# A change to a kernel

A Trainium2 kernel in raw Bass. Each change is traced through the code before it is run; then its result is given, and at the end why.

## The inputs

From the reference program:

~~~python
kernel_name = 'mk_recurrent_d2_jaxref_r8_d5fcc0'
~~~

The reference program's inputs, by name, type and shape:

~~~text
L0_attn_x: float32 [8, 256, 128]
L0_attn_W_in: float32 [256, 128]
L0_attn_W_conv: float32 [128, 1, 4]
L0_attn_b_conv: float32 [128]
L0_attn_W_xproj: float32 [32, 128]
L0_attn_W_dt: float32 [128, 128]
L0_attn_b_dt: float32 [128]
L0_attn_A_log: float32 [128, 16]
L0_attn_ln_gamma: float32 [128]
L0_attn_ln_beta: float32 [128]
L0_attn_W_out: float32 [128, 128]
L0_attn_b_out: float32 [128]
L0_ffn_Wr: float32 [128, 8]
L0_ffn_br: float32 [8]
L0_ffn_ln_g: float32 [128]
L0_ffn_ln_b: float32 [128]
L0_ffn_W1: float32 [8, 128, 512]
L0_ffn_b1: float32 [8, 512]
L0_ffn_W2: float32 [8, 512, 128]
L0_ffn_b2: float32 [8, 128]
L1_attn_in_proj_w: float32 [512, 128]
L1_attn_conv_w: float32 [256, 1, 4]
L1_attn_conv_b: float32 [256]
L1_attn_x_proj_w: float32 [192, 64]
L1_attn_dt_proj_w: float32 [256, 16]
L1_attn_dt_proj_b: float32 [256]
L1_attn_A_log: float32 [256, 16]
L1_attn_Dskip: float32 [256]
L1_attn_out_proj_w: float32 [128, 256]
L1_ffn_w_router: float32 [128, 8]
L1_ffn_w_gating: float32 [128, 8]
L1_ffn_w_gate: float32 [8, 128, 512]
L1_ffn_w_up: float32 [8, 128, 512]
L1_ffn_w_down: float32 [8, 512, 128]
~~~

## The kernel

This version passes the check below. Parts that the changes do not touch are left out, as marked.

~~~python
import concourse.bass as bass
from concourse import mybir
from contextlib import ExitStack
F32 = mybir.dt.float32
F32R = mybir.dt.float32r
ALU = mybir.AluOpType
ACT = mybir.ActivationFunctionType
AXX = mybir.AxisListType.X
B, L, D = 8, 256, 128
NB = 2
T = NB * L
PAIRS = B // NB
TT = T // 128
E, FT = 8, 4
UNITS = E * FT
N = 16
KC = 4
J1 = 2
C1 = J1 * N
Y_BANK, OUT_BANK, HID_BANK, DRIVE_BANK, UP_BANK, DX_BANK, HEAD_BANK = 0, 1, 2, 4, 5, 6, 7
RING = 4
SIX = 6
HIDS = 2
ROWS = 4
# ... lines 25 to 63 left out
CHUNKS1 = [c if c < 8 else c - 1 for c in range(C1)]
# ... lines 65 to 72 left out
PRODS = 2
LAST_GROUPS = [list(range(k, k + 4)) for k in range(0, 28, 4)] + [[28, 29], [30], [31]]
LAST_OF = {c: n for n, group in enumerate(LAST_GROUPS) for c in group}
LAST_SUM_AT = [max(CHUNKS1[group[-1]] + (4 if len(group) > 1 else 3), LATE + 1) for group in LAST_GROUPS]
LAST_Y = [LAST_OF[N * m + N - 1] + 1 for m in range(J1)]
FINISH_Y0 = CHUNKS1[N - 1] + SUM_LAG1 + 1
# ... lines 79 to 84 left out
DVE_LATE0 = {0: "y", 3: "yn1 yn2", 5: "shift", 7: "ynT", 9: "s gated"}
# ... lines 86 to 107 left out
for group in GROUPS0:
    free = range(RING_Y if len(group) == 1 else RING_Y - 1)
    PRODUCT_OF.append(min(free, key=lambda k: max([n for n, at in enumerate(PRODUCT_OF) if at == k], default=-1)))
def added(n):
    return sum(1 for group in GROUPS0[:n + 1] if len(group) > 1)
# ... lines 113 to 117 left out
    earlier = [n for n in range(min(g, PAIRS * N)) if CB_OF[n] == (CB_OF[g] if g < PAIRS * N else g - PAIRS * N)]
    return earlier[-1] if earlier else None
def cb_use(g):
# ... lines 121 to 127 stand in the diff
    return [c for c, at in enumerate(slots) if at == u]
def steps(slots):
    return " ".join(slots.values()).split()
# ... lines 131 to 133 left out
def pair_tail(own, last, s):
    i, u = divmod(s, UNITS)
    found = [(i, name) for name in now(last, u)] if i == PAIRS - 1 else []
    return ([(i - 1, name) for name in now(own, u + UNITS)] if i > 0 else []) + found
# ... lines 138 to 148 left out
    at, bank = STREAM.index(item), stream_bank(item)
    earlier = [k for k in items if stream_bank(k) == bank and STREAM.index(k) < at]
    return earlier[-1] if earlier else None
def added_last(c):
    return sum(1 for group in LAST_GROUPS for k in group[1:] if k < c)
def mixture_bank(i):
    return OUT_BANK if i == PAIRS - 1 else HEAD_BANK
# ... lines 156 to 160 left out
def freed(k, pair):
# ... lines 162 to 166 left out
    return max(n for n in range(UNITS) if PLACE[n] == PLACE[k]) + 1 - UNITS
class Signal:
    def __init__(self, sem, per0, per1, start):
        self.sem, self.per0, self.per1, self.start = sem, per0, per1, start
    def at0(self, i, n):
        return i * self.per0 + n + self.start
    def at1(self, i, n):
        return i * self.per1 + n + self.start + PAIRS * self.per0
class Chain:
    def __init__(self, eng, sem):
        self.eng, self.sem, self.n = eng, sem, 0
    def __call__(self, ins):
        self.n += 1
        ins.then_inc(self.sem, 1)
        self.eng.wait_ge(self.sem, self.n)
def build(nc, x, out, x1, crow, cwrow, sorted_in, sorted_out, w):
    ctx = ExitStack()
    with ctx:
        sb = lambda name, shape, dt=F32: ctx.enter_context(nc.sbuf_tensor(name, shape, dt))
# ... lines 186 to 188 left out
        def sig(name, per0=1, per1=1, start=1):
            signals.append(Signal(ctx.enter_context(nc.semaphore(name)), per0, per1, start))
            return signals[-1]
        bank = [ctx.enter_context(nc.psum_tensor(f"bank{k}", [128, 512], F32)) for k in range(8)]
# ... lines 193 to 199 left out
        ident, vec0, vec1, w_in0, w_r0, w_dt0, w_row0 = (part[n] for n in ("ident", "vec0", "vec1", "w_in0", "w_r0", "w_dt0", "w_row0"))
# ... lines 201 to 203 left out
        wh = sb("wh", [128, E, FT * 128], F32R)
        wl = sb("wl", [128, E, FT * 128], F32R)
        wd = sb("wd", [128, UNITS, D])
        wu = sb("wu", [128, E, FT * 128])
        xw = sb("xw", [128, 2, T])
        stage = xw
        negA0, negA1 = sb("negA0", [128, N]), sb("negA1", [128, J1 * N])
        half, ones = sb("half", [128, TT]), sb("ones", [128, 1])
# ... lines 212 to 217 stand in the diff
        def xn_tile(k):
            at = KC - 1 + 128 * (k % (L // 128))
            return XNP[:, k // (L // 128), at:at + 128]
# ... lines 221 to 251 left out
        CB = sb("CB", [128, ROWS, 2, T])
        decay, state = sb("decay", [128, SIX, T]), sb("state", [128, RING, T])
        drive = bank[DRIVE_BANK][:, :]
        product = sb("product", [128, PRODS + 1, T])
        addend = product[:, PRODS, :]
        xd, szm = sb("xd", [128, J1, T]), sb("szm", [128, J1, T])
        cwb = sb("cwb", [128, CWR, T])
        sg, hid = sb("sg", [128, SIX, T]), sb("hid", [128, 2, T])
# ... lines 260 to 276 left out
        xr, so = sb("xr", [128, TT, D]), sb("so", [128, TT, D])
        yn = so
        yfT = sb("yfT", [128, T])
        g = tg = tiles(yfT[:, :])
        no_first = product[:, 0, 0:NT * E]
# ... lines 282 to 289 left out
        zero_ready, zero_in = sig("zero_ready", start=0), sig("zero_in", start=0)
# ... lines 291 to 301 left out
        setup_act, setup_dve = sig("setup_act", start=0), sig("setup_dve", start=0)
        dve_step, pool_step, act_step = (ctx.enter_context(nc.semaphore(n)) for n in ("dve_step", "pool_step", "act_step"))
        x_in, r_in, x_out = sig("x_in", 0, 16, 0), sig("r_in", 16, 16, 0), sig("x_out", 16, 16, 0)
        rows_out = [sig("rows_out0", 32, 32), sig("rows_out1", 0, 32)]
        cb_in = [sig(f"cb_in{k}", 0, 32 * (C1 // ROWS), 0) for k in range(ROWS)]
# ... lines 307 to 313 left out
        head_read = sig("head_read", len(BANK0), len(BANK1))
# ... lines 315 to 319 left out
        xh_ready, xl_ready, xr_ready = sig("xh_ready", 0, 1), sig("xl_ready", 0, 1), sig("xr_ready", 0, 1)
        delta_ready, dx_ready = sig("delta_ready", 1, J1), sig("dx_ready", 1, J1)
        kept_ready = sig("kept_ready", 0, 1)
# ... lines 323 to 329 stand in the diff
        yfT_ready, yf_ps, tg_ready, g_ready = sig("yfT_ready", 0, 1), sig("yf_ps", 0, 1), sig("tg_ready"), sig("g_ready", 1, 1, 2)
        yT_ready, y_ps, yn_ready, ynT_ps, ynT_ready = sig("yT_ready", 1, J1), sig("y_ps", 1, 0), sig("yn_ready", 1, 0), sig("ynT_ps", 1, 0), sig("ynT_ready", 1, 0)
        tshift_ready = sig("tshift_ready", 1, 0, 0)
        tvar_ready, trstd_ready = sig("tvar_ready", 1, 0), sig("trstd_ready", 1, 0)
        yz_ready = sig("yz_ready", 0, J1)
        s_ps, s_read, gated, out_ready = sig("s_ps"), sig("s_read", 1, 0), sig("gated"), sig("out_ready")
# ... lines 336 to 338 left out
        def so_tile(i):
            return tiles(wu[:, i, :]) if i < 2 else so[:, :, :]
        def tail_bank(i):
            return bank[Y_BANK if i == PAIRS - 1 else UP_BANK]
        def cb_pair(g):
            k = CB_OF[g]
            return CB[:, k, :, :] if k < ROWS else cwb[:, :, :] if k == ROWS else szm[:, :, :]
# ... lines 346 to 357 left out
        def in1(i):
            return lambda signal, n: signal.at1(i, n)
        def extra_bank(j, name):
            return bank[BANK_OF10[name] if first_pair(j) else stream_bank(name)][:, :]
        def head_bank(j, name):
            return bank[BANK_OF10[name] if first_pair(j) else HEAD_BANK]
# ... lines 364 to 372 left out
        def _(sp):
# ... lines 374 to 380 left out
            def load_wd(e):
                sp.dma_start(wd[:, FT * e:FT * e + FT, :], w["Wd"][e].rearrange("(f p) d -> p f d", p=128)).then_inc(wd_in[e].sem, 16)
# ... lines 383 to 388 left out
            def load_cb0(g):
                if g % N == 0:
                    sp.wait_ge(rows_out[0].sem, rows_out[0].at0(g // N, 32))
                if cb_before(g) is not None:
                    sp.wait_ge(state_used.sem, state_used.at0(0, cb_before(g) + 1))
                src = crow[(g // N) % 2, 0, g % N:g % N + 1, :, :].rearrange("n k t -> n (k t)")
                sp.dma_start(cb_pair(g).rearrange("p k t -> p (k t)"), src.to_broadcast((128, 2 * T))).then_inc(cb0_in[CB_OF[g]].sem, 16)
            def load_cb1(j, c):
                if c % N == 0:
                    sp.wait_ge(rows_out[c // N].sem, rows_out[c // N].at1(j, 32))
                if j == 0 and c < ROWS:
                    sp.wait_ge(state_used.sem, state_used.at0(0, cb_before(PAIRS * N + c) + 1))
                else:
                    sp.wait_ge(state_used.sem, state_used.at1(j, c - ROWS + 1))
                m, n = c // N, c % N
                for h in range(2):
                    src = crow[j % 2, m, N * h + n:N * h + n + 1, :, :].rearrange("n k t -> n (k t)")
                    dst = CB[64 * h:64 * h + 64, c % ROWS, :, :].rearrange("p k t -> p (k t)")
                    sp.dma_start(dst, src.to_broadcast((64, 2 * T))).then_inc(cb_in[c % ROWS].sem, 16)
            def send_rows(j, layer, m):
                sp.wait_ge(*(use0(head_read, j, "row") if layer == 0 else use1(head_read, j, f"row{m}")))
# ... lines 410 to 424 left out
            def load_cw(j, e):
                if j == 0 and e == 0:
                    sp.wait_ge(state_used.sem, state_used.at0(0, max(g for g in range(PAIRS * N) if CB_OF[g] == ROWS) + 1))
# ... lines 428 to 433 left out
            def send_cw(j):
                sp.wait_ge(*use1(head_read, j, "cwT"))
                sp.dma_start(cwrow[j % 2, :, :], cwT[:, :]).then_inc(cw_out.sem, 16)
            def send_out(i, layer):
                at = out_ready.at0 if layer == 0 else out_ready.at1
                sp.wait_ge(out_ready.sem, at(i, 1))
                sp.dma_start(tokens(x1 if layer == 0 else out, i), so_tile(i) if layer == 0 else so[:, :, :]).then_inc(x_out.sem, 16)
            def load_residual(i, layer):
                at = out_ready.at0 if layer == 0 else out_ready.at1
                sp.wait_ge(out_ready.sem, at(i, 0))
                sp.dma_start(xr[:, :, :], tokens(x if layer == 0 else x1, i)).then_inc(r_in.sem, 16)
# ... lines 445 to 450 left out
            sp.wait_ge(zero_ready.sem, zero_ready.at0(0, 1))
# ... lines 452 to 537 left out
        def _(dve):
            v = nc.vector
            step = Chain(dve, dve_step)
            def split_low(e):
                dve.wait_ge(wh_ready.sem, wh_ready.at0(0, e + 1))
                v.tensor_tensor(wl[:, e, :], stage[:, e % 2, :], wh[:, e, :].bitcast(F32), ALU.subtract).then_inc(wl_ready.sem, 1)
# ... lines 544 to 601 left out
            def route_slots():
                dve.wait_ge(rank_ps.sem, rank_ps.at0(0, 1))
                dve.wait_ge(setup_dve.sem, setup_dve.at0(0, SETUP_DVE))
# ... lines 605 to 623 left out
                v.tensor_scalar(rows_of[:, :], owner_f[:, :], r_lane, None, ALU.add).then_inc(rows_of_ready.sem, 1)
            def tap(m, k, col, ready):
                cv = by_batch(conv[:, m, :])
                ins = v.scalar_tensor_tensor(out=cv, in0=xpad[:, m, :, k:k + L], scalar=col("conv", KC * m + k),
# ... lines 628 to 630 left out
                else:
                    ins.then_inc(ready.sem, 1)
# ... lines 633 to 636 left out
            def head0(name, j):
# ... lines 638 to 641 left out
                if name == "xs":
                    dve.wait_ge(th_ready.sem, th_ready.at0(j, 1))
                    dve.wait_ge(dx_ready.sem, dx_ready.at0(j, 0))
                    v.scalar_tensor_tensor(out=xs[:, 0, :], in0=th[:, :], scalar=1.0, in1=conv[:, 0, :],
                                           op0=ALU.add, op1=ALU.mult).then_inc(xs_ready.sem, 1)
                if name == "zx":
                    dve.wait_ge(*use0(head_ps, j, "z"))
                    dve.wait_ge(xs_ready.sem, xs_ready.at0(j, 1))
                    v.tensor_tensor(xs[:, 1, :], xs[:, 0, :], bank[HEAD_BANK][:, :], ALU.mult).then_inc(head_read.sem, 1)
# ... lines 651 to 654 left out
            def form_delta(at, k, m, tiles_, decayed):
# ... lines 656 to 658 left out
                v.tensor_tensor(delta[:, k, :], sp_x[:, m, :], sp_l[:, m, :], ALU.add).then_inc(delta_ready.sem, 1)
# ... lines 660 to 663 left out
            def drive0(g):
                dve.wait_ge(dx_ready.sem, dx_ready.at0(g // N, 1))
                cb_ready(dve, g)
                dve.wait_ge(state_ready.sem, state_ready.at0(0, g))
                v.tensor_tensor(drive, dx, cb_pair(g)[:, 1, :], ALU.mult).then_inc(drive_ready.sem, 1)
            def scan0(g):
                dve.wait_ge(decay_ready.sem, decay_ready.at0(0, g + 1))
                dve.wait_ge(drive_ready.sem, drive_ready.at0(0, g + 1))
                if g >= RING:
                    dve.wait_ge(state_used.sem, state_used.at0(0, g - RING + 1))
                v.tensor_tensor_scan(state[:, g % RING, :], place0(g), drive, 0.0, ALU.mult, ALU.add).then_inc(state_ready.sem, 1)
            def multiply0(g):
                dve.wait_ge(state_ready.sem, state_ready.at0(0, g + 1))
# ... lines 677 to 679 left out
                v.tensor_tensor(product[:, PRODUCT_OF[n], :], state[:, g % RING, :], cb_pair(g)[:, 0, :], ALU.mult).then_inc(state_used.sem, 1)
            def form_drive(at, c, m, tiles_):
                dve.wait_ge(dx_ready.sem, at(dx_ready, m + 1))
                dve.wait_ge(cb_in[c % ROWS].sem, at(cb_in[c % ROWS], (16 if tiles_ == 1 else 32) * (c // ROWS + 1)))
                dve.wait_ge(state_ready.sem, at(state_ready, c))
                v.tensor_tensor(drive, dx, CB[:, c % ROWS, 1, :], ALU.mult).then_inc(drive_ready.sem, 1)
            def scan(at, c):
                dve.wait_ge(decay_ready.sem, at(decay_ready, c + 1))
                dve.wait_ge(drive_ready.sem, at(drive_ready, c + 1))
                dve.wait_ge(state_used.sem, at(state_used, max(c - RING + 1, 0)))
                v.tensor_tensor_scan(state[:, c % RING, :], decay[:, PLACE[c], :], drive, 0.0,
                                     ALU.mult, ALU.add).then_inc(state_ready.sem, 1)
            def tail(i, name):
                if name == "y":
                    dve.wait_ge(summed.sem, summed.at0(0, SUMMED_BY[i]))
                    v.tensor_tensor(yT[:, 0, :], x_tile(i), bank[Y_BANK][:, :], ALU.add).then_inc(yT_ready.sem, 1)
# ... lines 696 to 700 left out
                if name == "ynT":
                    dve.wait_ge(ynT_ps.sem, ynT_ps.at0(i, 1))
                    v.tensor_scalar(ynT, tail_bank(i)[:, :], col0("gam"), col0("bet"), ALU.mult, ALU.add).then_inc(ynT_ready.sem, 1)
# ... lines 704 to 714 left out
            def gate0(i):
                dve.wait_ge(tg_ready.sem, tg_ready.at0(i, 1))
                v.scalar_tensor_tensor(out=tg[:, :, :], in0=tg[:, :, :], scalar=1.0, in1=got, op0=ALU.add, op1=ALU.mult).then_inc(g_ready.sem, 1)
            def gated0(i):
                dve.wait_ge(g_ready.sem, g_ready.at0(i, 1))
# ... lines 720 to 724 left out
                last.then_inc(gated.sem, 1)
# ... lines 726 to 749 left out
            def head1(name, j):
# ... lines 751 to 761 left out
                if name == "lmax":
                    dve.wait_ge(*use1(head_ps, j, "logits"))
                    lps = bank[HEAD_BANK][:, 0:2 * TT * E].rearrange("p (k e) -> p k e", e=E)
                    step(v.tensor_reduce(lmax[:, :], lps, AXX, ALU.max))
                    v.tensor_tensor(lg[:, :, :], lps, over_e(lmax[:, :]), ALU.subtract).then_inc(head_read.sem, 1)
                if name == "soft1":
                    dve.wait_ge(lexp_ready.sem, lexp_ready.at1(j, 1))
                    step(v.tensor_reduce(lsum[:, :], lexp[:, :, :], AXX, ALU.add))
                    step(v.reciprocal(linv[:, :], lsum[:, :]))
                    step(v.tensor_tensor(lexp[:, :, :], lexp[:, :, :], over_e(linv[:, :]), ALU.mult))
                if name == "soft2":
                    step(v.tensor_tensor(cw[:, :, :], lexp[:, 0:TT, :], lexp[:, TT:, :], ALU.mult))
                    step(v.tensor_reduce(lsum[:, 0:TT], cw[:, :, :], AXX, ALU.add))
                    step(v.tensor_scalar(lsum[:, 0:TT], lsum[:, 0:TT], 1e-9, None, ALU.add))
# ... lines 776 to 784 left out
            def low1(i):
                dve.wait_ge(xh_ready.sem, xh_ready.at1(i, 1))
                src = by_batch(bank[HEAD_BANK][:, :]) if first_pair(i) else XNT
                v.tensor_tensor(by_batch(XL[:, :]), src, by_batch(XH[:, :].bitcast(F32)), ALU.subtract).then_inc(xl_ready.sem, 1)
            def finish_hidden(i, u):
                dve.wait_ge(up_ps.sem, up_ps.at1(i, u + 1))
# ... lines 791 to 796 stand in the diff
                    dve.wait_ge(summed.sem, summed.at0(0, len(GROUPS0) + LAST_Y[m]))
                    v.tensor_tensor(yT[:, m, :], xd[:, m, :], bank[HEAD_BANK][:, :], ALU.add).then_inc(yT_ready.sem, 1)
                else:
                    dve.wait_ge(group_ready.sem, group_ready.at1(i, m + 1))
                    v.tensor_tensor(yT[:, m, :], xd[:, m, :], product[:, m, :], ALU.add).then_inc(yT_ready.sem, 1)
# ... lines 802 to 805 left out
            def slot1(i, u, head=None, j=None, late=None):
                at = in1(i)
                if late and late is not first_late:
                    late(u)
                for k, c in enumerate(now(CHUNKS1, u - 1)):
# ... lines 811 to 815 left out
                if u == 0:
                    form_dx(at, 0, 0, 0, 0)
                    for c in now(CHUNKS1, u):
                        form_drive(at, c, 0, J1)
                if u > 0:
                    for c in now(CHUNKS1, u)[:1]:
                        if c == N:
                            form_dx(at, 1, 1, 1, N)
# ... lines 824 to 829 stand in the diff
                    for name in now(DVE1, u):
                        head1(name, i + 1)
            def late1(i, u):
                if u < 2:
                    finish_hidden(i, UNITS - 2 + u)
                if u == 3:
                    finish_y(i, 1)
                if u == 5:
                    dve.wait_ge(tg_ready.sem, tg_ready.at1(i, 1))
                    v.scalar_tensor_tensor(out=g[:, :, :], in0=tg[:, :, :], scalar=1.0, in1=tiles(bank[mixture_bank(i)][:, :]),
                                           op0=ALU.add, op1=ALU.mult).then_inc(g_ready.sem, 1)
                if u == 5:
                    dve.wait_ge(g_ready.sem, g_ready.at1(i, 1))
# ... lines 843 to 848 stand in the diff
            v.memset(ones[:, :], 1.0).then_inc(setup_dve.sem, 1)
            v.memset(ones128[:, :], 1.0).then_inc(setup_dve.sem, 1)
            step(v.memset(top_row[:, :], 0.0))
            v.memset(top_row[0:1, :], 1.0).then_inc(setup_dve.sem, 1)
            step(v.memset(no_first, 1.0))
# ... lines 854 to 859 stand in the diff
            first_stats(1)
            first_norm(0)
            dve.wait_ge(setup_act.sem, setup_act.at0(0, 1))
            v.tensor_scalar(negA0[:, :], negA0[:, :], -1.0, None, ALU.mult).then_inc(setup_dve.sem, 1)
            v.tensor_scalar(negA1[:, :], negA1[:, :], -1.0, None, ALU.mult).then_inc(setup_dve.sem, 1)
            v.tensor_scalar(vec0[:, 0:KC + 1], vec0[:, 0:KC + 1], 0.5, None, ALU.mult).then_inc(setup_dve.sem, 1)
            dve.wait_ge(setup_dve.sem, setup_dve.at0(0, SETUP_DVE))
# ... lines 867 to 888 left out
            for s in range(PAIRS * UNITS):
# ... lines 890 to 892 left out
            for i in range(PAIRS - 1):
                for u in range(LATE if i else FIRST_LATE, UNITS):
# ... lines 895 to 897 left out
            for u in range(LATE, UNITS):
# ... lines 899 to 902 left out
        def _(pool):
# ... lines 904 to 930 left out
            def fetch(i):
# ... lines 932 to 934 left out
                else:
                    pool.wait_ge(g_ready.sem, g_ready.at0(i, 0))
# ... lines 937 to 951 left out
            def multiply1(i, c):
                if i == PAIRS - 1:
                    multiply_last(c)
                    return
                at = in1(i)
                m, k = divmod(c, N)
                pool.wait_ge(state_ready.sem, at(state_ready, c + 1))
                pool.wait_ge(cb_in[c % ROWS].sem, at(cb_in[c % ROWS], 32 * (c // ROWS + 1)))
                cs = CB[:, c % ROWS, 0, :]
                if k == 0:
                    if i == 0:
                        pool.wait_ge(summed.sem, summed.at0(0, len(GROUPS0)))
                    else:
                        pool.wait_ge(yT_ready.sem, yT_ready.at1(i - 1, m + 1))
                    p.tensor_tensor(product[:, m, :], state[:, c % RING, :], cs, ALU.mult).then_inc(state_used.sem, 1)
                else:
                    pool.wait_ge(group_ready.sem, at(group_ready, m))
                    p.tensor_tensor(addend, state[:, c % RING, :], cs, ALU.mult).then_inc(state_used.sem, 1)
                    pool.wait_ge(state_used.sem, at(state_used, c + 1))
                    ins = p.tensor_tensor(product[:, m, :], product[:, m, :], addend, ALU.add)
                    if k == N - 1:
                        ins.then_inc(group_ready.sem, 1)
                    else:
                        step(ins)
            def multiply_last(c):
                i = PAIRS - 1
                pool.wait_ge(state_ready.sem, state_ready.at1(i, c + 1))
                pool.wait_ge(cb_in[c % ROWS].sem, cb_in[c % ROWS].at1(i, 32 * (c // ROWS + 1)))
                cs = CB[:, c % ROWS, 0, :]
                n = LAST_OF[c]
                group, here = LAST_GROUPS[n], product[:, n % PRODS, :]
                if c == group[0]:
                    if n < PRODS:
                        pool.wait_ge(yT_ready.sem, yT_ready.at1(i - 1, n + 1))
                    else:
                        pool.wait_ge(summed.sem, summed.at0(0, len(GROUPS0) + n - PRODS + 1))
                    p.tensor_tensor(here, state[:, c % RING, :], cs, ALU.mult).then_inc(state_used.sem, 1)
                else:
                    if n > 0 or c > 1:
                        pool.wait_ge(last_ready.sem, last_ready.at0(0, added_last(c)))
                    else:
                        pool.wait_ge(group_ready.sem, group_ready.at1(i, 0))
                    p.tensor_tensor(addend, state[:, c % RING, :], cs, ALU.mult).then_inc(state_used.sem, 1)
                    pool.wait_ge(state_used.sem, state_used.at1(i, c + 1))
                    p.tensor_tensor(here, here, addend, ALU.add).then_inc(last_ready.sem, 1)
            def multiply0(g):
                pool.wait_ge(state_ready.sem, state_ready.at0(0, g + 1))
# ... lines 999 to 1002 left out
                if g == GROUPS0[n][0]:
                    if product_before(n, PRODUCT_OF[n]):
                        pool.wait_ge(summed.sem, summed.at0(0, product_before(n, PRODUCT_OF[n])))
                    if len(GROUPS0[n]) > 1 and product_before(n, PRODS):
                        pool.wait_ge(summed.sem, summed.at0(0, product_before(n, PRODS)))
                    if PRODUCT_OF[n] == PRODS and added(n):
                        pool.wait_ge(product_ready.sem, product_ready.at0(0, added(n)))
                    p.tensor_tensor(here, state[:, g % RING, :], cs, ALU.mult).then_inc(state_used.sem, 1)
                else:
                    if added(n - 1):
                        pool.wait_ge(product_ready.sem, product_ready.at0(0, added(n - 1)))
                    p.tensor_tensor(addend, state[:, g % RING, :], cs, ALU.mult).then_inc(state_used.sem, 1)
                    pool.wait_ge(state_used.sem, state_used.at0(0, g + 1))
                    ins = p.tensor_tensor(here, here, addend, ALU.add)
                    if g == GROUPS0[n][-1]:
                        ins.then_inc(product_ready.sem, 1)
# ... lines 1019 to 1028 left out
            def slot0(s):
                i, u = divmod(s, UNITS)
# ... lines 1031 to 1045 left out
            def add_residual(tile, at):
                pool.wait_ge(gated.sem, at(gated, 1))
                pool.wait_ge(r_in.sem, at(r_in, 16))
                p.tensor_tensor(tile, tile, xr[:, :, :], ALU.add).then_inc(out_ready.sem, 1)
# ... lines 1050 to 1055 left out
            def weigh_tokens(i, e):
                if e == 0 and first_pair(i):
                    pool.wait_ge(*use1(head_read, i, "xnT"))
# ... lines 1059 to 1066 left out
            def slot1(i, u, head=None, j=None, late=None):
                if u == 0 and late is first_late:
                    pool.wait_ge(wl_ready.sem, wl_ready.at0(0, E))
                    weigh_tokens(i, 0)
# ... lines 1071 to 1077 stand in the diff
                if u == LATE + 2:
                    pool.wait_ge(sp_l_ready.sem, at(sp_l_ready, 1))
                    pool.wait_ge(sp_x_ready.sem, at(sp_x_ready, J1))
                    pool.wait_ge(decay_ready.sem, at(decay_ready, 0))
                    pool.wait_ge(delta_ready.sem, at(delta_ready, 1))
                    p.tensor_tensor(delta[:, 1, :], sp_x[:, 1, :], sp_l[:, 1, :], ALU.add).then_inc(delta_ready.sem, 1)
# ... lines 1084 to 1089 left out
                if i + 1 < PAIRS:
                    if u == XW_SLOT:
                        weigh_tokens(i + 1, 0)
# ... lines 1093 to 1099 stand in the diff
            first_root(1)
            first_root(2)
            first_root(3)
# ... lines 1103 to 1108 left out
            for s in range(PAIRS * UNITS):
# ... lines 1110 to 1112 left out
            for i in range(PAIRS - 1):
                for u in range(LATE if i else FIRST_LATE, UNITS):
# ... lines 1115 to 1117 left out
            for u in range(LATE, UNITS):
# ... lines 1119 to 1122 left out
        def _(act):
            a = nc.scalar
            step = Chain(act, act_step)
            hb = bank[HEAD_BANK]
            def split_high(e):
                act.wait_ge(stage_in[e].sem, stage_in[e].at0(0, 16))
                a.activation(wh[:, e, :], stage[:, e % 2, :], ACT.Copy).then_inc(wh_ready.sem, 1)
# ... lines 1130 to 1147 left out
            def softplus(src, m, bdt, at_x, at_delta, at_l):
# ... lines 1149 to 1151 left out
                a.activation(sp_x[:, m, :], src[:, :], ACT.Relu, bias=bdt).then_inc(head_read.sem, 1)
# ... lines 1153 to 1155 left out
            def head0(name, j):
                if name == "xin":
                    act.wait_ge(*use0(head_ps, j, "xin"))
                    a.activation(xpad[:, 0, :, KC - 1:], by_batch(hb[:, :]), ACT.Copy).then_inc(head_read.sem, 1)
# ... lines 1160 to 1171 left out
                if name == "row":
                    act.wait_ge(*use0(head_ps, j, "row"))
                    act.wait_ge(rows_out[0].sem, rows_out[0].at0(j, 0))
                    a.activation(rows[:, 0, :], hb[0:96, :], ACT.Copy).then_inc(head_read.sem, 1)
            def head1(name, j):
# ... lines 1177 to 1184 left out
                if name == "xnT":
# ... lines 1186 to 1190 left out
                    a.activation(XNT, by_batch(hb[:, :]), ACT.Copy).then_inc(head_read.sem, 1)
                if name in ("xs0", "xs1"):
# ... lines 1193 to 1195 left out
                    a.activation(xs[:, m, :], extra_bank(j, f"xi{m}"), ACT.Silu, bias=col1("bconv", m)).then_inc(head_read.sem, 1)
# ... lines 1197 to 1200 left out
                if name == "lexp":
                    act.wait_ge(*use1(head_read, j, "logits"))
                    a.activation(lexp[:, 0:TT, :], lg[:, 0:TT, :], ACT.Exp)
                    a.activation(lexp[:, TT:, :], lg[:, TT:, :], ACT.Exp, scale=1.0 / GATE_TEMP).then_inc(lexp_ready.sem, 1)
                if name in ("sz0", "sz1"):
                    act.wait_ge(*use1(head_ps, j, f"z{m}"))
                    act.wait_ge(kept_ready.sem, kept_ready.at1(j, 0))
                    a.activation(sz[:, m, :], extra_bank(j, f"z{m}"), ACT.Silu).then_inc(head_read.sem, 1)
                if name == "cwT":
                    act.wait_ge(*use1(head_ps, j, "cwT"))
                    act.wait_ge(cw_out.sem, cw_out.at1(j, 0))
                    a.activation(cwT[:, :], head_bank(j, "cwT")[0:E, :], ACT.Copy).then_inc(head_read.sem, 1)
                if name in ("row0", "row1"):
                    act.wait_ge(*use1(head_ps, j, name))
                    act.wait_ge(rows_out[m].sem, rows_out[m].at1(j, 0))
                    a.activation(rows[:, m, :], head_bank(j, name)[0:96, :], ACT.Copy).then_inc(head_read.sem, 1)
# ... lines 1217 to 1229 left out
            def hand_over1(i):
                act.wait_ge(*use1(head_read, i, "xnT"))
                act.wait_ge(hid_ps.sem, hid_ps.at1(i, 0))
                a.activation(by_batch(XH[:, :]), XNT, ACT.Copy).then_inc(xh_ready.sem, 1)
            def keep(i):
                act.wait_ge(*use1(head_read, i, "xi1"))
# ... lines 1236 to 1238 left out
                act.wait_ge(*use1(head_read, i, "z1"))
                act.wait_ge(yz_ready.sem, yz_ready.at1(i, 0))
                a.activation(szm[:, :, :], sz[:, :, :], ACT.Copy, scale=0.5).then_inc(kept_ready.sem, 1)
            def exponential(at, c, m, negA, free):
                act.wait_ge(delta_ready.sem, at(delta_ready, m + 1))
                act.wait_ge(state_ready.sem, at(state_ready, free))
                a.activation(by_batch(decay[:, PLACE[c], :])[:, :, 1:], by_batch(delta[:, m, :])[:, :, 1:], ACT.Exp,
                             scale=negA[:, c:c + 1]).then_inc(decay_ready.sem, 1)
            def decay0(g):
                act.wait_ge(delta_ready.sem, delta_ready.at0(g // N, 1))
                if g >= SIX:
                    act.wait_ge(state_ready.sem, state_ready.at0(0, g - SIX + 1))
# ... lines 1251 to 1266 left out
            def take_out(b):
# ... lines 1268 to 1270 left out
                a.activation(blk_out[:, b % 2, :, :], bank[OUT_BANK][:, 0:BLOCK].rearrange("p (k d) -> p k d", k=2), ACT.Copy).then_inc(blk_out_ready.sem, 1)
            def tanh0(i):
                act.wait_ge(got_in.sem, got_in.at0(i, 16 * TT))
                act.wait_ge(hp_ready.sem, hp_ready.at0(0, 1))
                act.wait_ge(gated.sem, gated.at0(i, 0))
# ... lines 1276 to 1312 left out
            def late0(i, u):
                for name in now(ACT_LATE0, u):
                    tail(i, name)
                if u == 2:
                    head1("xr", 0)
# ... lines 1318 to 1321 left out
            def slot1(i, u, head=None, j=None, late=None):
                e = u // FT
                if u == 0 and late is first_late:
                    act.wait_ge(g_ready.sem, g_ready.at0(PAIRS, 0))
# ... lines 1326 to 1336 left out
                elif late:
                    late(u)
                if u == (LATE if i else FIRST_LATE):
                    keep(i)
                if i + 1 < PAIRS:
# ... lines 1342 to 1352 stand in the diff
            a.activation(negA0[:, :], vec0[:, V0["alog"]:V0["alog"] + N], ACT.Exp)
            a.activation(negA1[:, :], vec1[:, V1["alog"]:V1["alog"] + J1 * N], ACT.Exp).then_inc(setup_act.sem, 1)
            first_norm(0)
            copy_x(0)
            first_norm(1)
            act.wait_ge(setup_dve.sem, setup_dve.at0(0, SETUP_DVE))
# ... lines 1359 to 1372 left out
            for s in range(PAIRS * UNITS):
# ... lines 1374 to 1376 left out
            for i in range(PAIRS - 1):
                for u in range(LATE if i else FIRST_LATE, UNITS):
# ... lines 1379 to 1381 left out
            for u in range(LATE, UNITS):
# ... lines 1383 to 1386 left out
        def _(pe):
            t = nc.tensor
            hb = bank[HEAD_BANK]
            def transposes(dst, src, done):
                for k in range(TT):
                    last = t.transpose(dst[:, 128 * k:128 * k + 128], src(k), ident[:, :])
# ... lines 1393 to 1411 left out
            def head0(name, j):
                pe.wait_ge(head_read.sem, head_read.at0(j, BANK0.index(name)))
# ... lines 1414 to 1452 left out
            def head_free(j, name):
# ... lines 1454 to 1459 left out
                pe.wait_ge(head_read.sem, head_read.at1(j, order.index(same[-1]) + 1 if same else 0))
# ... lines 1461 to 1468 left out
            def project(j, name, taps):
                m = int(name[2])
                dst = extra_bank(j, name[:3])
                for k in taps:
                    w_k = w_cv[:, k, :] if k < KC - 1 else w_in1[:, 0:J1 * 128]
                    ins = t.matmul(by_batch(dst), w_k[:, 128 * m:128 * m + 128], XNP[:, :, k:k + L], start=(k == 0), stop=(k == KC - 1))
                if KC - 1 in taps:
                    ins.then_inc(head_ps.sem, 1)
            def head1(name, j):
# ... lines 1478 to 1484 left out
                if name == "xnT":
                    if not first_pair(j):
                        pe.wait_ge(g_ready.sem, g_ready.at1(j, -1))
                    pe.wait_ge(xn_ready.sem, xn_ready.at1(j, 1))
                    transposes(hb, lambda k: xn[:, k, :], head_ps)
                if name in ("xi0", "xi0a"):
                    pe.wait_ge(*use1(head_read, j, "xnT"))
# ... lines 1492 to 1510 left out
                if name == "cwT":
                    pe.wait_ge(choice_ready.sem, choice_ready.at1(j, 1))
                    for k in range(TT):
                        last = t.transpose(head_bank(j, name)[0:E, 128 * k:128 * k + 128], cw[:, k, :], ident[:, :])
                    last.then_inc(head_ps.sem, 1)
                m = int(name[-1]) if name[-1] in "01" else 0
                if name in ("row0", "row1"):
                    pe.wait_ge(*use1(head_read, j, f"xi{m}"))
                    head_product(head_bank(j, name)[0:96, :], w_row1[:, 96 * m:96 * m + 96], xs[:, m, :])
                if name in ("dt0", "dt1"):
                    pe.wait_ge(*use1(head_read, j, f"row{m}"))
                    head_product(head_bank(j, name)[:, :], w_dt1[32:64, 128 * m:128 * m + 128], rows[32:64, m, :])
            def three_passes(dst, e, f, stop):
                ws = slice(128 * f, 128 * f + 128)
                t.matmul(dst, wh[:, e, ws], XH[:, :], start=True, stop=False)
                t.matmul(dst, wh[:, e, ws], XL[:, :], start=False, stop=False)
                return t.matmul(dst, wl[:, e, ws], XH[:, :], start=False, stop=stop)
            def sum_product(n):
                group = GROUPS0[n]
                i, c = divmod(group[0], N)
                if c == 0:
                    pe.wait_ge(yT_ready.sem, yT_ready.at0(i, 0))
                if len(group) == 1:
                    pe.wait_ge(state_used.sem, state_used.at0(0, group[0] + 1))
                else:
                    pe.wait_ge(product_ready.sem, product_ready.at0(0, added(n)))
                t.matmul(bank[Y_BANK][:, :], ident[:, :], product[:, PRODUCT_OF[n], :], start=(c == 0), stop=(group[-1] % N == N - 1)).then_inc(summed.sem, 1)
            def sum_last(n):
                group = LAST_GROUPS[n]
                if n == 0:
                    pe.wait_ge(g_ready.sem, g_ready.at1(PAIRS - 1, 0))
# ... lines 1542 to 1552 stand in the diff
                if u == 0:
                    pe.wait_ge(xl_ready.sem, xl_ready.at1(i, 1))
                    if first_pair(i):
                        pe.wait_ge(*use1(head_read, 0, "cwT"))
# ... lines 1557 to 1559 left out
                if before is None:
                    pe.wait_ge(silu_ready.sem, silu_ready.at1(i, u + 1 - HIDS))
                elif isinstance(before, int):
                    pe.wait_ge(silu_ready.sem, silu_ready.at1(i, before + 1))
                else:
                    pe.wait_ge(*use1(head_read, i + 1, before))
# ... lines 1566 to 1584 left out
            def slot0(s):
                i, u = divmod(s, UNITS)
# ... lines 1587 to 1600 left out
            def transpose_mixture(i, at, last_read):
                pe.wait_ge(yfT_ready.sem, at(yfT_ready, 1))
                pe.wait_ge(head_read.sem, last_read)
                transposes(bank[mixture_bank(i)], lambda k: yfT[:, 128 * k:128 * k + 128], yf_ps)
# ... lines 1605 to 1607 left out
            def up1(i, u):
# ... lines 1609 to 1614 left out
                if up_before(i, u) is None:
# ... lines 1616 to 1618 left out
                if u == (LATE if i else FIRST_LATE):
                    pe.wait_ge(s_read.sem, s_read.at1(i, 0))
                    pe.wait_ge(gated.sem, gated.at1(i, 0))
                t.matmul(bank[up_bank(i, u)][:, :], wu[:, e, 128 * f:128 * f + 128], xw[:, e % 2, :], start=True, stop=True).then_inc(up_ps.sem, 1)
            def down1(i, u):
                if u == 0:
                    if i == 0:
                        pe.wait_ge(head_read.sem, head_read.at1(1, 0))
                    pe.wait_ge(yfT_ready.sem, yfT_ready.at1(i, 0))
# ... lines 1628 to 1634 stand in the diff
                    late(u)
                more = i + 1 < PAIRS
                if u % FT == 0:
                    for k in range(1 if more and u // FT in EXTRA else 2, FT):
                        gate1(i, u + k)
                if u % FT == FT - 1 and u + 1 < UNITS:
# ... lines 1641 to 1652 left out
                if u == UNITS - 1 and more:
# ... lines 1654 to 1661 left out
            def late1(i, u):
                if u == 0:
                    up1(i, UNITS - 1)
                if u < LAG1:
                    down1(i, UNITS - LAG1 + u)
# ... lines 1667 to 1674 stand in the diff
                    for k in range(TT):
                        for m in range(J1):
                            last = t.matmul(bank[Y_BANK][:, 128 * k:128 * k + 128], yT[:, m, 128 * k:128 * k + 128], w_out1[:, m, :],
# ... lines 1678 to 1680 left out
            pe.wait_ge(setup_dve.sem, setup_dve.at0(0, SETUP_DVE - 3))
# ... lines 1682 to 1695 left out
            for s in range(PAIRS * UNITS):
# ... lines 1697 to 1699 left out
            for i in range(PAIRS - 1):
                for u in range(LATE if i else FIRST_LATE, UNITS):
# ... lines 1702 to 1704 left out
            for u in range(LATE, UNITS):
# ... lines 1706 to 1780 left out
~~~

## The check

Each version is built for the chip and then run in the instruction-level simulator with its race detector on. The run must end, and the outputs must be finite and agree with the reference within bounds. A version can fail by a data race, a semaphore race, a deadlock, NaN or inf, wrong values, a read of memory that it has not written, or a refusal by the build. The simulator fills memory that was never written with NaN and refuses most reads of bytes that still belong to an earlier tile.

## Change 1, to the kernel above

~~~diff
--- before.py
+++ after.py
@@ -121,7 +121,7 @@
     return CB_OF[:g + 1].count(CB_OF[g])
 EARLY = dict(ident=128, vec0=V0_COLS, w_in0=2 * D, w_r0=E, w_dt0=D, w_row0=96, vec1=V1_COLS)
 LATER = dict(w_out0=D, w_in1=2 * J1 * 128, w_r1=2 * E, w_row1=J1 * 96, w_out1=J1 * D)
-SETUP_DVE = 16
+SETUP_DVE = 17
 def now(slots, u):
     if isinstance(slots, dict):
         return slots.get(u, "").split()
@@ -212,6 +212,7 @@
         ones128, top_row = sb("ones128", [128, 128]), sb("top_row", [128, 128])
         warm = sb("warm", [128, 1])
         idle = sb("idle", [128, 1])
+        nought = sb("nought", [32, 128], F32R)
         xt, xn = sb("xt", [128, TT, D]), sb("xn", [128, TT, D])
         XNP = sb("XNP", [128, NB, KC - 1 + L])
         XNT = XNP[:, :, KC - 1:]
@@ -323,7 +324,7 @@
         drive_ready, decay_ready = sig("drive_ready", N, C1), sig("decay_ready", N, C1)
         state_ready, state_used = sig("state_ready", N, C1), sig("state_used", N, C1)
         product_ready = sig("product_ready", 0, 0)
-        last_ready = sig("last_ready", 0, 0, 0)
+        last_ready, end_ready = sig("last_ready", 0, 0, 0), sig("end_ready", start=0)
         group_ready, summed = sig("group_ready", 0, J1), sig("summed", 0, 0)
         hid_ps, hid_ready, down_done = sig("hid_ps", 0, UNITS), sig("hid_ready", 0, UNITS, 2), sig("down_done", 0, UNITS, 2)
         xw_ready, silu_ready, up_ps = sig("xw_ready", 0, E), sig("silu_ready", 0, UNITS, 2), sig("up_ps", 0, UNITS, FT + 1)
@@ -791,6 +792,11 @@
                 dve.wait_ge(silu_ready.sem, silu_ready.at1(i, u + 1))
                 dve.wait_ge(down_done.sem, down_done.at1(i, u - 1))
                 v.tensor_tensor(hid[:, u % 2, :], sg[:, PLACE[u], :], bank[up_bank(i, u)][:, :], ALU.mult).then_inc(hid_ready.sem, 1)
+            def multiply_end():
+                i, c = PAIRS - 1, C1 - 1
+                dve.wait_ge(state_ready.sem, state_ready.at1(i, c + 1))
+                dve.wait_ge(last_ready.sem, last_ready.at0(0, added_last(c)))
+                v.tensor_tensor(addend, state[:, c % RING, :], CB[:, c % ROWS, 0, :], ALU.mult).then_inc(end_ready.sem, 1)
             def finish_y(i, m):
                 dve.wait_ge(kept_ready.sem, kept_ready.at1(i, 1))
                 if i == PAIRS - 1:
@@ -824,6 +830,8 @@
                         form_drive(at, c, c // N, J1)
                 if late is first_late:
                     late(u)
+                if i == PAIRS - 1 and CHUNKS1[C1 - 1] == u - 1:
+                    multiply_end()
                 if u == FINISH_Y0:
                     finish_y(i, 0)
                 if i + 1 < PAIRS:
@@ -843,6 +851,10 @@
                     dve.wait_ge(s_ps.sem, s_ps.at1(i, 1))
                     dve.wait_ge(x_out.sem, x_out.at1(i, 0))
                     v.tensor_tensor(so[:, :, :], g[:, :, :], tiles(bank[Y_BANK][:, :]), ALU.mult).then_inc(gated.sem, 1)
+                    if i == PAIRS - 1:
+                        dve.wait_ge(gated.sem, gated.at1(i, 1))
+                        dve.wait_ge(r_in.sem, r_in.at1(i, 16))
+                        v.tensor_tensor(so[:, :, :], so[:, :, :], xr[:, :, :], ALU.add).then_inc(out_ready.sem, 1)
             first_late = lambda u: late0(PAIRS - 1, u)
             v.memset(half[:, :], -0.5).then_inc(setup_dve.sem, 1)
             v.memset(yfT[:, :], 0.0).then_inc(zero_ready.sem, 1)
@@ -854,6 +866,8 @@
             v.memset(no_first.rearrange("p (e k) -> p e k", e=E)[:, :, 0:1], 0.0).then_inc(setup_dve.sem, 1)
             v.memset(xpad[:, :, :, 0:KC - 1].rearrange("p j b l -> p (j b) l"), 0.0).then_inc(setup_dve.sem, 1)
             v.memset(XNP[:, :, 0:KC - 1], 0.0).then_inc(setup_dve.sem, 1)
+            dve.wait_ge(zero_ready.sem, zero_ready.at0(0, 1))
+            v.tensor_copy(nought[:, :], yfT[0:32, 0:128]).then_inc(setup_dve.sem, 1)
             for k in range(SIX):
                 v.memset(by_batch(decay[:, k, :])[:, :, 0:1], 0.0).then_inc(setup_dve.sem, 1)
             first_stats(0)
@@ -1071,7 +1085,8 @@
                 if u == 0:
                     weigh_tokens(i, 1)
                 for c in now(CHUNKS1, u - 1):
-                    multiply1(i, c)
+                    if i < PAIRS - 1 or c < C1 - 1:
+                        multiply1(i, c)
                 if u > 0 and late:
                     late(u)
                 at = in1(i)
@@ -1093,7 +1108,7 @@
                     for name in now(POOL1, u):
                         head1(name, i + 1)
             def late1(i, u):
-                if u == 5:
+                if u == 5 and i < PAIRS - 1:
                     add_residual(so[:, :, :], in1(i))
             first_late = lambda u: late0(PAIRS - 1, u)
             first_root(0)
@@ -1342,11 +1357,16 @@
                     for name in now(ACT1, u):
                         head1(name, i + 1)
             def late1(i, u):
-                if u == 2:
+                if u == 2 and i < PAIRS - 1:
                     act.wait_ge(down_done.sem, down_done.at1(i, UNITS))
                     a.activation(yfT[:, :], bank[OUT_BANK][:, :], ACT.Copy).then_inc(yfT_ready.sem, 1)
                 if u == 4:
-                    act.wait_ge(yf_ps.sem, yf_ps.at1(i, 1))
+                    if i < PAIRS - 1:
+                        act.wait_ge(yf_ps.sem, yf_ps.at1(i, 1))
+                    else:
+                        act.wait_ge(down_done.sem, down_done.at1(i, UNITS))
+                        act.wait_ge(yfT_ready.sem, yfT_ready.at1(i, 0))
+                        act.wait_ge(g_ready.sem, g_ready.at1(i, 0))
                     a.activation(tg[:, :, :], tiles(bank[mixture_bank(i)][:, :]), ACT.Tanh, scale=0.5).then_inc(tg_ready.sem, 1)
             first_late = lambda u: late0(PAIRS - 1, u)
             act.wait_ge(early_in.sem, early_in.at0(0, 16))
@@ -1542,11 +1562,13 @@
                     pe.wait_ge(head_read.sem, head_read.at1(PAIRS, 0))
                 if n == LAST_Y[0]:
                     pe.wait_ge(yT_ready.sem, yT_ready.at1(PAIRS - 1, 1))
-                if len(group) == 1:
+                if group[-1] == C1 - 1:
+                    pe.wait_ge(end_ready.sem, end_ready.at0(0, 1))
+                elif len(group) == 1:
                     pe.wait_ge(state_used.sem, state_used.at1(PAIRS - 1, group[0] + 1))
                 else:
                     pe.wait_ge(last_ready.sem, last_ready.at0(0, added_last(group[-1] + 1)))
-                t.matmul(bank[HEAD_BANK][:, :], ident[:, :], product[:, n % PRODS, :], start=(n in (0, LAST_Y[0])),
+                t.matmul(bank[HEAD_BANK][:, :], ident[:, :], product[:, PRODS if n == len(LAST_GROUPS) - 1 else n % PRODS, :], start=(n in (0, LAST_Y[0])),
                          stop=(n + 1 in LAST_Y)).then_inc(summed.sem, 1)
             def gate1(i, u):
                 e, f = u // FT, u % FT
@@ -1628,7 +1650,14 @@
                 if u % FT == 0:
                     pe.wait_ge(wd_in[u // FT].sem, wd_in[u // FT].at0(0, 16))
                 pe.wait_ge(hid_ready.sem, hid_ready.at1(i, u + 1))
-                ins = t.matmul(bank[OUT_BANK][:, :], wd[:, u, :], hid[:, u % 2, :], start=(u == 0), stop=(u == UNITS - 1))
+                if i == PAIRS - 1:
+                    if u == 0:
+                        t.matmul(bank[OUT_BANK][:, :], nought[:, :], wh[0:32, 0, :], start=True, stop=False)
+                    for k in range(TT):
+                        ins = t.matmul(bank[OUT_BANK][:, 128 * k:128 * k + 128], hid[:, u % 2, 128 * k:128 * k + 128], wd[:, u, :],
+                                       start=False, stop=(u == UNITS - 1 and k == TT - 1))
+                else:
+                    ins = t.matmul(bank[OUT_BANK][:, :], wd[:, u, :], hid[:, u % 2, :], start=(u == 0), stop=(u == UNITS - 1))
                 ins.then_inc(down_done.sem, 1)
             def slot1(i, u, head=None, j=None, late=None):
                 if u == 0 and late:
@@ -1667,8 +1696,8 @@
                 if i == PAIRS - 1:
                     for n in now(LAST_SUM_AT, UNITS + u):
                         sum_last(n)
-                if u == 3:
-                    transpose_mixture(i, in1(i), head_read.at1(PAIRS, 0) if i is PAIRS - 1 else head_read.at1(i + 2, 0))
+                if u == 3 and i < PAIRS - 1:
+                    transpose_mixture(i, in1(i), head_read.at1(i + 2, 0))
                 if u == 4:
                     pe.wait_ge(yz_ready.sem, yz_ready.at1(i, J1))
                     pe.wait_ge(hid_ready.sem, hid_ready.at1(i, UNITS + (SPARED - 1 if i + 1 < PAIRS else 0)))
~~~

### Trace

1. Hunks in order:
 - `SETUP_DVE` goes 16 to 17.
 - New SBUF `nought` [32,128] F32R.
 - New semaphore `end_ready`, start 0.
 - DVE gains `multiply_end` (writes `addend`, i.e. `product[:, 2, :]`), called when `CHUNKS1[31] == u - 1` in the last pair.
 - DVE late1 adds the last residual into `so` and increments `out_ready`.
 - DVE setup fills `nought` from `yfT`.
 - Pool skips chunk 31 and the residual of the last pair.
 - ACT skips the `yfT` copy there, and its tanh takes new waits.
 - PE `sum_last(9)` waits `end_ready` and reads slot 2.
 - PE `down1` in pair 3 writes [token, d] blocks of OUT_BANK after a zero matmul.
 - PE drops `transpose_mixture(3)`.

2. Setup count. Increments on `setup_dve`: half, ones, ones128, top_row, no_first, xpad, XNP make 7; six decay memsets make 13; negA0, negA1, vec0 make 16. The copy to `nought` is the eighth, so the total is 17, matching the constant. PE waits `SETUP_DVE - 3` = 14 = 7 + 1 + 6, still everything before the three scalings, with `nought` among them.

3. Source of `nought`. `yfT` is memset to 0.0 with `zero_ready`, and DVE waits `zero_ready.at0(0,1)` = 1 before the copy. This matters, since the Trainium skill's Vector engine page says same-engine order alone does not make a read-after-write safe. Could ACT overwrite `yfT` before the copy reads it? ACT waits for all 17 before its main loop, so no. The SP zero DMA only reads `yfT`.

4. Zero matmul operands. Stationary is `nought[:, :]` (K=32, M=128), moving is `wh[0:32, 0, :]` (K=32, N=512), both F32R, both from partition 0. The output is 128x512 fp32, one bank. `wh` comes from an ACT Copy of weights and earlier gate matmuls read it, so it is finite and written. The product is 0 everywhere.

5. Accumulation. Would four column blocks in one bank clear each other? Only the zero matmul has `start=True`. The PSUM page of the skill says it clears the bank's bits, overwrites, and sets them on its columns, here all 512 on all four quadrants. Every later block at columns 0, 128, 256, 384 has `start=False` and adds. For u=0, block 0 becomes 0 + product; for u=15 each block adds; at u=31, k=3 carries stop. Blocks 0 to 2 have no stop of their own, but stop has no effect on data.

6. Shapes and values. `hid[:, u % 2, 128k:128k+128]` is [f, token] and `wd[:, u, :]` is [f, d], so the output is [token, d] at columns 128k. The old path made [d, token], copied it to `yfT`, then transposed each 128-token tile to columns 128k of the same OUT_BANK (`mixture_bank(3)`). The layout is identical.

7. `down_done`. One increment per u, on the k=3 matmul. DVE reuses `hid` after `down_done.at1(i, u - 1)`. Matmuls complete in program order, so blocks 0 to 2 have finished reading. The count stays 32 per pair; ACT waits at1(3,32) = 96 + 32 + 2 = 130.

8. OUT_BANK before pair 3. PE at u=0 keeps `yfT_ready.at1(3,0)` = 4: initial 1 plus the copies of pairs 0, 1, 2. The pair 2 read of OUT_BANK is therefore over. No copy makes the count 5, and its printed user, `transpose_mixture(3)`, is removed too.

9. ACT tanh, pair 3. It writes `tg`, which is `yfT`. Question: is the pair 2 read of `g` in the `so` product over? The new `g_ready.at1(3,0)` = 3 + 2 + 4 = 9 is initial 2 + 4 + 3, covering the pair 2 write of g but not its later read. That read increments `gated`. `up1` at the LATE slot waits `gated.at1(i,0)` on PE, and this precedes the final `down_done` on which ACT waits. The ordering holds. The pair 2 PE transposes that read `yfT` lie earlier in the PE stream. The dropped `yf_ps` wait ordered OUT_BANK after a transpose that is gone. DVE reads OUT_BANK only after `tg_ready`, so no engine pair collides.

10. `multiply_end` slot. `CHUNKS1[31]` = 30, so it runs at u = 31. `now(CHUNKS1, 30)` is [31] in the loop at the top of DVE's slot, whose body (lines 811 to 815) is left out; the slot fits a scan of chunk 31 before it. The function waits `state_ready.at1(3, 32)`. CB row 3 was already waited for by DVE in `form_drive(31)`, with 32 * 8, and no later chunk refills it in the last pair.

11. `addend` reuse. `added_last(31)` = 7 groups x 3 + 1 for chunk 29 = 22. The last Pool user of slot 2 is the add of chunk 29, whose completion makes 22. Chunk 30 is a group of one and writes slot 8 % 2 = 0. The DVE write is therefore ordered after every Pool access of slot 2.

12. Can that wait deadlock? Pool chunk 28 (group 7) needs PE sum 5, at slot `CHUNKS1[23] + 4` = 26. PE at slot 26 needs hidden tiles that DVE made in earlier slots. Chunk 29 runs in Pool slot 29. Neither needs anything after DVE's slot 31 stop, so there is no cycle. Chunk 30 needs sum 6 (slot 30), and DVE does not wait on chunk 30.

13. PE sum 9. `LAST_SUM_AT[9]` = 30 + 3 = 33, late slot u=1, after DVE slot 31. `group[-1] == C1 - 1` holds only for [31]; it waits `end_ready` 1 and reads `product[:, 2, :]`. Sum 8 still reads slot 0 under `state_used.at1(3, 31)`, which Pool chunk 30 supplies. `summed` still counts 10. The missing 32nd `state_used` had PE's sum 9 as its user; printed scan and load waits reach at most at1(3, 29) and at1(3, 28).

14. Residual. DVE waits `gated.at1(3,1)` = 9, then `r_in.at1(3,16)` = 48 + 16 + 64 = 128. The load waits `out_ready.at1(3,0)` = 8, supplied by initial 1 + 4 + 3 Pool adds, so no cycle. The DVE increment is the ninth and follows the eighth through SP and `r_in`, so increments from two engines cannot be confused. `send_out` waits 9. Pool skips its own, so the total is unchanged. `so` was freed by `x_out.at1(3,0)`.

15. Removed `transpose_mixture(3)` waits. It also held `head_read.at1(PAIRS, 0)`; `sum_last(0)` already waits that on PE. The Y_BANK product at u=4 keeps `yz_ready` and `hid_ready.at1(3, 32)`, which cover the streaming readers.

16. Space. `nought` costs 512 bytes per partition; many allocations are left out, so the total cannot be formed. The end-of-kernel lines are also unseen.

17. Weighing. No printed line yields a race, a cycle or a wrong value. The riskiest access is the DVE write of `addend`, closed by `last_ready` at 22; next is the four-block accumulation, closed by the full-bank zero matmul. Remaining doubt is in SBUF space and how a group whose stop sits on one block is treated. The forecast is a pass.

Verdict before the run: it passes the check (chance of passing: 85 in 100).

### Result

The version passed the check. It also gave the right result on a Trainium2 chip.

## Why change 1 passed

A near version failed with a semaphore race:

~~~text
SemaphoreRace: PE (I-8945) waits for semaphore $215 state_used >= 192, which can be met by Pool (I-5115) (incremented it to 192) and also by DVE (I-3578) (incremented it to 193): on hardware the wait may pass after either.
~~~

From that version to this one (the hunks that bear on the fault; 4 others are left out):

~~~diff
--- before.py
+++ after.py
@@ -324,5 +325,5 @@
         state_ready, state_used = sig("state_ready", N, C1), sig("state_used", N, C1)
         product_ready = sig("product_ready", 0, 0)
-        last_ready = sig("last_ready", 0, 0, 0)
+        last_ready, end_ready = sig("last_ready", 0, 0, 0), sig("end_ready", start=0)
         group_ready, summed = sig("group_ready", 0, J1), sig("summed", 0, 0)
         hid_ps, hid_ready, down_done = sig("hid_ps", 0, UNITS), sig("hid_ready", 0, UNITS, 2), sig("down_done", 0, UNITS, 2)
@@ -796,5 +797,5 @@
                 dve.wait_ge(state_ready.sem, state_ready.at1(i, c + 1))
                 dve.wait_ge(last_ready.sem, last_ready.at0(0, added_last(c)))
-                v.tensor_tensor(addend, state[:, c % RING, :], CB[:, c % ROWS, 0, :], ALU.mult).then_inc(state_used.sem, 1)
+                v.tensor_tensor(addend, state[:, c % RING, :], CB[:, c % ROWS, 0, :], ALU.mult).then_inc(end_ready.sem, 1)
             def finish_y(i, m):
                 dve.wait_ge(kept_ready.sem, kept_ready.at1(i, 1))
@@ -1560,5 +1563,7 @@
                 if n == LAST_Y[0]:
                     pe.wait_ge(yT_ready.sem, yT_ready.at1(PAIRS - 1, 1))
-                if len(group) == 1:
+                if group[-1] == C1 - 1:
+                    pe.wait_ge(end_ready.sem, end_ready.at0(0, 1))
+                elif len(group) == 1:
                     pe.wait_ge(state_used.sem, state_used.at1(PAIRS - 1, group[0] + 1))
                 else:
~~~

The easiest place to break was the move of chunk 31's multiply from Pool to DVE. `multiply_end` waits for `state_ready` and for `last_ready` at 22, which covers Pool through chunk 29 but not chunk 30. DVE may therefore finish chunk 31 before Pool finishes chunk 30.

The line that keeps this right is `.then_inc(end_ready.sem, 1)`. It is paired with PE's `pe.wait_ge(end_ready.sem, end_ready.at0(0, 1))`, a wait for 1 that has a single source.

The near version incremented `state_used` there instead. PE's wait for group [30] is `state_used.at1(3, 31)` = 96 + 31 + 1 + 64 = 192. The message names exactly that wait, met by Pool's increment to 192 and also by DVE's to 193. If DVE came first, its increment would supply 192, and PE could read product slot 0 before Pool's chunk 30 product was there.

The deciding rule behind the message: an increment that a wait does not count, but that could meet it in place of one that it counts, must be ordered after that wait or after the increments that it counts. In the passing version only Pool raises `state_used` in this stretch.

Four other hunks between the two versions are not printed here; the message shows nothing about them.

The trace in hindsight. Step 13 carried the decision: sum 8 takes its 192 from Pool chunk 30 and sum 9 takes `end_ready` 1. Step 11 supplied the 22. The trace never said that DVE may overtake Pool's chunk 30, which is why a separate semaphore is used; step 14 discussed mixed increments only for `out_ready`.

False in step 13: "printed scan and load waits reach at most at1(3, 29) and at1(3, 28)". The scan of chunk 31 waits for 31 - 4 + 1 = 28, so both stop at at1(3, 28). The conclusion stands.

Steps 10 and 12 leaned on left-out slot order, and step 3's reading of the zero DMA on left-out lines. The pass settles the doubts on SBUF space and on the stop flag sitting on one block.

To carry over. When one producer of a counted series moves to another engine, check whether its increment can arrive before the previous producer's and meet that one's wait. If nothing orders the two increments, a semaphore of its own for the moved producer removes the ambiguity.
